# A change to a kernel

A Trainium2 kernel in raw Bass. Each change is traced through the code before it is run; then its result is given, and at the end why.

## The inputs

From the reference program:

~~~python
kernel_name = 'mk_prb_d2_jaxref_r8_92b0a2'
~~~

The reference program's inputs, by name, type and shape:

~~~text
L0_attn_x: float32 [1, 2048, 128]
L0_attn_norm_weight: float32 [128]
L0_attn_Wk: float32 [64, 128]
L0_attn_Wv: float32 [128, 128]
L0_attn_Wq: float32 [64, 128]
L0_attn_eta: float32 [64]
L0_attn_Wout: float32 [128, 128]
L0_ffn_w_gate: float32 [128, 16]
L0_ffn_w_noise: float32 [128, 16]
L0_ffn_W1: float32 [16, 128, 256]
L0_ffn_b1: float32 [16, 256]
L0_ffn_W2: float32 [16, 256, 128]
L0_ffn_b2: float32 [16, 128]
L1_attn_wq: float32 [1, 128, 128]
L1_attn_wk: float32 [1, 128, 128]
L1_attn_wv: float32 [1, 128, 128]
L1_attn_wo: float32 [128, 128]
L1_ffn_w1_w: float32 [512, 128]
L1_ffn_w1_s: float32 [512]
L1_ffn_w2_w: float32 [512, 128]
L1_ffn_w2_s: float32 [512]
L1_ffn_h1_w: float32 [512, 512]
L1_ffn_h1_s: float32 [512]
L1_ffn_h2_w: float32 [512, 512]
L1_ffn_h2_s: float32 [512]
L1_ffn_w3_w: float32 [128, 512]
L1_ffn_w3_s: float32 [128]
~~~

## The kernel

This version passes the check below. Parts that the changes do not touch are left out, as marked.

~~~python
from contextlib import ExitStack
import numpy as np
import concourse.bass as bass
from concourse import mybir
ALU = mybir.AluOpType
ACT = mybir.ActivationFunctionType
AX = mybir.AxisListType
F32 = mybir.dt.float32
I32 = mybir.dt.int32
F16, BF16 = mybir.dt.float16, mybir.dt.bfloat16
P = 128
T, D = 2048, 128
NT = T // P
F = 64
HALF = 16
S = T // HALF
L = 2 * HALF
W = S
# ... lines 19 to 21 left out
BANK = 512
# ... lines 23 to 32 left out
C_ID, C_CAUSAL, C_ONES, C_END = 0, 128, 256, 384
PAD = 32
RW = PAD + L + 4
R_G, R_T, R_X, R_Q, R_SQ, R_CD, R_D, R_C, R_R, R_B, R_S, R_P, R_E = 0, 1, 2, 4, 5, 6, 7, 9, 10, 12, 13, 16, 17
STEP = 3
SCAN = R_E + 1
FAR = 13
FAR_BANK = 4
# ... lines 41 to 48 stand in the diff
def shape_constants():
    c = np.zeros((P, C_END), np.float32)
    i = np.arange(P)
    c[:, C_ID:C_ID + P] = np.eye(P)
    c[:, C_CAUSAL:C_CAUSAL + P] = np.where(i[None, :] > i[:, None], -1e30, 0.0)
    c[:, C_ONES:C_ONES + P] = 1.0
    return c
# ... lines 56 to 58 left out
    def did(self, instruction):
        instruction.then_inc(self.semaphore, 1)
        self.n += 1
        return self.n
    def need(self, n):
        self.engine.wait_ge(self.semaphore, n + self.offset)
def program(nc, a, out):
    with ExitStack() as ctx:
        def sb(name, shape, dt=F32):
            return ctx.enter_context(nc.sbuf_tensor(name, shape, dt))
        def sem(name):
            return ctx.enter_context(nc.semaphore(name))
        x = sb("x", [P, NT, D])
        xn = sb("xn", [P, NT, D])
        xT = sb("xT", [P, T])
        con = sb("con", [P, C_END])
        ident = con[:, C_ID:C_ID + P]
        ones = con[:, C_ONES:C_ONES + P]
# ... lines 77 to 83 left out
        w2e = sb("w2e", [P, 2, D])
        b1e = sb("b1e", [P, 2])
        b2e = sb("b2e", [1, D])
        st = sb("st", [P, NT, 6])
        mv = sb("mv", [P, NT, 2])
        lnt = sb("lnt", [P, 7, NT])
# ... lines 90 to 93 left out
        arena = sb("arena", [P, 45000])
# ... lines 95 to 103 left out
        HT = take(2 * T).rearrange("p (h t) -> p h t", h=2)
# ... lines 105 to 114 left out
        QT, QE = take(T // 2), take(T // 2)
# ... lines 116 to 118 left out
        CC = take(3 * (L + 1) * L).rearrange("p (q j t) -> p q j t", q=3, j=L + 1)
        g_at = at[0]
        Crf = take(L * 4 * L)
# ... lines 122 to 125 left out
        Y = Yf.rearrange("p (l t) -> p l t", l=L)
        STf = take(SCAN * RW)
        ST = STf.rearrange("p (r t) -> p r t", t=RW)
        lane = take(10 * L).rearrange("p (r t) -> p r t", t=L)
        VB, MM, KD, FD, M2, MR, MZ, WJ, T0, T1 = range(10)
        VS = take(2 * L).rearrange("p (r t) -> p r t", r=2)
        VJ, SB = VS[:, 0, :], VS[:, 1, :]
        SG = take(L * SCAN).rearrange("p (j k) -> p j k", k=SCAN)
        HS = take(L + 1)
        AL = take(L)
# ... lines 136 to 149 left out
        OJF = [take((L - 1 - j) * HALF).rearrange("p (l t) -> p l t", t=HALF) for j in range(FAR, HALF)]
        GA, GY = (take(FAR * HALF).rearrange("p (l t) -> p l t", t=HALF) for _ in range(2))
# ... lines 152 to 196 left out
        mxs, nbs, rsum, rinv = (lnt[:, i, :] for i in range(2, 6))
        PS = ctx.enter_context(nc.psum_tensor("PS", [P, 8, BANK], F32))
        flag = sb("flag", [1, 1], I32)
        fits_flag = sb("fits_flag", [1, 1], I32)
        x_in = [sem(f"x_in{c}") for c in range(4)]
        early_in, eta_in, moe_in, late_in = sem("early_in"), sem("eta_in"), sem("moe_in"), sem("late_in")
        dve_order, act_order, pool_order, loop_order = (
            sem(n) for n in ("dve_order", "act_order", "pool_order", "loop_order"))
        var_ready, sd_ready = sem("var_ready"), sem("sd_ready")
        xr_ready, xn_ready, set_once, warm_set = sem("xr_ready"), sem("xn_ready"), sem("set_once"), sem("warm_set")
        xrt_done, xrt_act, xrt_dve = sem("xrt_done"), sem("xrt_act"), sem("xrt_dve")
        k_done, v_done, kphi_act, vx_ready = sem("k_done"), sem("v_done"), sem("kphi_act"), sem("vx_ready")
        vt_act, vt_dve = sem("vt_act"), sem("vt_dve")
        eta_set, k_ready, ku_ready, ku_act = sem("eta_set"), sem("k_ready"), sem("ku_ready"), sem("ku_act")
        vgram_done, vgram_act, gram_done, gram_act, gram_dve, lanes_done, lanes_act = (
            sem(n) for n in ("vgram_done", "vgram_act", "gram_done", "gram_act", "gram_dve", "lanes_done", "lanes_act"))
# ... lines 213 to 221 stand in the diff
        ao_done, x1_ready = sem("ao_done"), sem("x1_ready")
        token_ready, state_ready, pred_done, d2_ready, ss_done, s_ready = (
            sem(n) for n in ("token_ready", "state_ready", "pred_done", "d2_ready", "ss_done", "s_ready"))
        rows_ready, sum_done, sq_rows_ready, sq_done, var_s_ready, sd_s_ready = (
            sem(n) for n in ("rows_ready", "sum_done", "sq_rows_ready", "sq_done", "var_s_ready", "sd_s_ready"))
        gmt_done, gmt_act, gmw_done, gmw_act = (sem(n) for n in ("gmt_done", "gmt_act", "gmw_done", "gmw_act"))
        tab_in, small_in, h_in = sem("tab_in"), sem("small_in"), [sem(f"h_in{i}") for i in range(2)]
        var2_ready, sd2_ready, shift_ready, xn2_act, xn2_dve, xt2_done, xt2_act = (
            sem(n) for n in ("var2_ready", "sd2_ready", "shift_ready", "xn2_act", "xn2_dve", "xt2_done", "xt2_act"))
        wvo_done, wvo_act, turn_done, skip_done, skip_act, rope_dve, turned_dve, turned_pool = (
            sem(n) for n in ("wvo_done", "wvo_act", "turn_done", "skip_done", "skip_act", "rope_dve", "turned_dve", "turned_pool"))
        v1_done, v1_act = sem("v1_done"), sem("v1_act")
        s_done, bias_ready, p_ready, pt_done, pt_act, pv_done, pv_read = (
            sem(n) for n in ("s_done", "bias_ready", "p_ready", "pt_done", "pt_act", "pv_done", "pv_read"))
        z_done, tanh_ready, hA_ready = sem("z_done"), sem("tanh_ready"), sem("hA_ready")
        g1_done, g1_act, g2_done, g2_act, y_done, out_ready = (
            sem(n) for n in ("g1_done", "g1_act", "g2_done", "g2_act", "y_done", "out_ready"))
        scales_ready, mask_act = sem("scales_ready"), sem("mask_act")
        w16_ready, xh_act, xl_ready, gate_high, gate_low, wsq_act, wc_ready, tern_ready, rest_ready, low_ready = (
            sem(n) for n in ("w16_ready", "xh_act", "xl_ready", "gate_high", "gate_low", "wsq_act", "wc_ready", "tern_ready", "rest_ready", "low_ready"))
        sums_ready, sums_done, reach_ready, fits_ready, fits_done, fits_set = (sem(n) for n in ("sums_ready", "sums_done", "reach_ready", "fits_ready", "fits_done", "fits_set"))
        gw_in, gz_done, gt_ready, ga_ready, gh_done, gb_ready, gy_done, gy_read, net_order = (
            sem(n) for n in ("gw_in", "gz_done", "gt_ready", "ga_ready", "gh_done", "gb_ready", "gy_done", "gy_read", "net_order"))
        out_sem = sem("out_sem")
# ... lines 246 to 250 left out
        FULL = 3 * NT // 4
        SCORE_BANK = [gi % (3 if t < FULL else 4) for t in range(NT) for gi, _, _ in groups_of(t)]
# ... lines 253 to 273 left out
        BEHIND_AT = {4: (0,), 5: (1,), 6: (2,), 8: (3,), 9: (4,), 10: (5,)}
# ... lines 275 to 283 left out
        def _(sp):
# ... lines 285 to 290 left out
            sp.dma_start(w2e[:], a["L0_ffn_W2"][EXPERT].rearrange("(k p) o -> p k o", p=P)).then_inc(moe_in, 16)
            sp.dma_start(b1e[:], a["b1_by_partition"][EXPERT]).then_inc(moe_in, 16)
            sp.dma_start(b2e[:], a["L0_ffn_b2"][EXPERT:EXPERT + 1, :]).then_inc(moe_in, 16)
# ... lines 294 to 298 left out
            sp.dma_start(s3, a["L1_ffn_w3_s"].rearrange("(o d) -> o d", o=1).broadcast_to([P, D])).then_inc(small_in, 16)
# ... lines 300 to 302 left out
            sp.wait_ge(x1_ready, 4)
            sp.dma_start(h1S, a["h1_T"]).then_inc(h_in[0], 16)
            sp.wait_ge(turned_dve, 4)
            sp.wait_ge(turned_pool, 4)
            sp.dma_start(h2S, a["h2_T"]).then_inc(h_in[1], 16)
            for c in range(4):
# ... lines 309 to 314 stand in the diff
            with engine.If(agreed == 0):
                run()
        def network_general_path(engine, run):
            engine.wait_ge(fits_set, 1)
            fit = engine.value_load(fits_flag[0:1, 0:1], min_val=0, max_val=1)
            with engine.If(fit == 0):
                run()
        @block.tensor
        def _(pe):
            mm, tr = nc.tensor.matmul, nc.tensor.transpose
            def keep_warm(n, b):
                for _ in range(n):
                    mm(PS[:, b, :], warm[:, 0:P], warm[:, :], start=True, stop=True)
            pe.wait_ge(warm_set, 1)
            keep_warm(9, 7)
            pe.wait_ge(x_in[1], 16)
            keep_warm(4, 7)
            pe.wait_ge(var_ready, 1)
            keep_warm(3, 7)
            pe.wait_ge(early_in, 16 * 4)
            def turned_in(h):
                for n in range(8 * h, 8 * h + 8):
                    pe.wait_ge(xr_ready, n + 1)
                    i = tr(PS[:, n // 4, (n % 4) * P:(n % 4 + 1) * P], XR[:, n, :], ident)
# ... lines 339 to 402 left out
            i.then_inc(q_done, 1)
            pe.wait_ge(xn_ready, NT)
            for n in range(NT):
# ... lines 406 to 408 left out
                if n % 4 == 3:
                    i.then_inc(xnt_done, 1)
# ... lines 411 to 414 left out
            mm(PS[0:L, 7, F + 2 * D:F + 2 * D + 1], lane[:, MM, :], con[:, C_ID + LAST:C_ID + LAST + 1], start=True, stop=True).then_inc(last_done, 1)
            keep_warm(8, 6)
            pe.wait_ge(moe_in, 64)
            for h in range(2):
                for ch in range(4):
                    if h == 0:
                        pe.wait_ge(xnt_act, ch + 1)
                    if (h, ch) == (0, 0):
                        pe.wait_ge(qphi_act, 2)
# ... lines 424 to 426 left out
            def behind(k):
                sh = con[:, C_ID + 1:C_ID + 1 + P]
                b = BEHIND_BANK[k]
                if k == 0:
                    pe.wait_ge(tables_ready, 1)
                if k == 2:
                    pe.wait_ge(sb_ready, 1)
                if k == 3:
                    pe.wait_ge(near_ready, 1)
                if k >= 3:
                    pe.wait_ge(behind_act, (1, 2, 6)[k - 3])
# ... lines 438 to 440 left out
                elif k == 2:
                    n = HALF * HALF
                    mm(PS[:, b, 0:n], sh, CC[:, 0, 1:HALF + 1, 0:HALF], start=True, stop=True)
                    mm(PS[:, b, n:n + HALF], sh, ST[:, R_G, PAD:PAD + HALF], start=True, stop=True)
                    mm(PS[:, b, n + HALF:n + 4 * HALF], sh, ST[:, R_CD:R_B + 1:STEP, PAD:PAD + HALF], start=True, stop=True)
                    i = mm(PS[:, b, n + 4 * HALF:n + 6 * HALF], sh, VS[:, :, 0:HALF], start=True, stop=True)
                else:
                    n0 = BANK * (k - 3)
# ... lines 449 to 472 stand in the diff
                        h0 = F * (c % 2)
                        i = mm(PS[:, c, k * P:(k + 1) * P], QT[h0:h0 + F, (4 * two + k) * P:(4 * two + k + 1) * P], MW[h0:h0 + F, :], start=False, stop=(k == 3))
                        if k == 3:
                            i.then_inc(ao_done, 1)
# ... lines 477 to 487 stand in the diff
            mm(PS[0:L, 5, 0:1], SG[:, :, 1], con[:, C_ID + LAST:C_ID + LAST + 1], start=True, stop=True).then_inc(gcol_done, 1)
            keep_warm(1, 4)
            pe.wait_ge(rh_ready, 1)
            mm(PS[:, 6, HALF:HALF + 1], con[:, C_ID + LAST:C_ID + LAST + 1].broadcast_to([P, P]), rh[:, 1:2], start=True, stop=True).then_inc(rhb_done, 1)
            pe.wait_ge(c0_ready, 1)
            mm(PS[0:W - 1, 5, HALF:2 * HALF], con[0:W, C_ID + 1:C_ID + W], c0, start=True, stop=True).then_inc(shift_done, 1)
# ... lines 494 to 497 left out
            keep_warm(1, 4)
            pe.wait_ge(agree_ready, 1)
            mm(PS[0:1, 5, 1:2], agree[0:W - 1, :], con[0:W - 1, C_ONES:C_ONES + 1], start=True, stop=True).then_inc(count_done, 1)
            def general():
# ... lines 502 to 511 left out
                    mm(PS[:, 7, 1:2], ones[0:F, :], r2, start=True, stop=True).then_inc(sq_done, 1)
                pe.wait_ge(state_ready, T + 1)
                tr(PS[:, 4, 0:F], MS, con[0:F, C_ID:C_ID + F]).then_inc(gmt_done, 1)
                pe.wait_ge(gmt_act, 1)
                mm(PS[0:F, 7, 0:D], MT, woutT[:, :], start=True, stop=True).then_inc(gmw_done, 1)
                pe.wait_ge(gmw_act, 2)
                for c in range(4):
# ... lines 519 to 524 stand in the diff
                memory_output(two, 0, 4)
            keep_warm(4, 4)
            general_path(pe, general)
            keep_warm(2, 4)
            def normed(c):
                b = 4 * ((c + 1) % 2)
                pe.wait_ge(xn2_act, 2 * c + 2)
# ... lines 532 to 534 left out
                for n in range(4 * c, 4 * c + 4):
                    i = tr(PS[:, b, (n % 4) * P:(n % 4 + 1) * P], xn[:, n, :], ident)
# ... lines 537 to 686 left out
        def _(act):
            f = nc.scalar.activation
            o = Order(act, act_order)
            act.dma_start(con[:], a["shape_constants"]).then_inc(early_in, 16)
            act.dma_start(wkT[:], a["WkT"]).then_inc(early_in, 16)
            act.dma_start(wvT[:], a["WvT"]).then_inc(early_in, 16)
            def deviations_in(h):
                act.wait_ge(var_ready, h + 1)
                f(lnt[:, 0:2, 8 * h:8 * h + 8], lnt[:, 0:2, 8 * h:8 * h + 8], ACT.Sqrt).then_inc(sd_ready, 1)
            def values_out(ch):
                act.wait_ge(v_done, ch + 1)
                f(VT[:, ch * BANK:(ch + 1) * BANK], bank(ch), ACT.Copy).then_inc(vt_act, 1)
            def values_gram(r):
                b, s0, cnt = V_RUNS[r]
                act.wait_ge(vgram_done, r + 1)
                f(G[2 * L:3 * L, :, s0:s0 + cnt].rearrange("p j s -> p s j"), PS[0:L, b, 0:cnt * (HALF + 1)].rearrange("p (s j) -> p s j", s=cnt),
                  ACT.Copy).then_inc(vgram_act, 1)
            deviations_in(0)
            act.wait_ge(early_in, 16 * 4)
            for b in range(2):
                act.wait_ge(xrt_done, b + 1)
                f(xrT[:, b * BANK:(b + 1) * BANK], bank(b), ACT.Copy, scale=normw[:, 0:1]).then_inc(xrt_act, 1)
# ... lines 709 to 712 left out
            def keys(g):
# ... lines 714 to 716 left out
                f(e, e, ACT.Exp, scale=-1.0).then_inc(kphi_act, 1)
            def scaled_keys(g):
# ... lines 719 to 722 left out
                f(KU[:, c0:c1, 1, 0:HALF], KU[:, c0:c1, 0, 0:HALF], ACT.Copy, scale=etac[:, 0:1]).then_inc(ku_act, 1)
                f(KU[:, c0:c1 - 1, 1, HALF:L], KU[:, c0 + 1:c1, 0, 0:HALF], ACT.Copy, scale=etac[:, 0:1]).then_inc(ku_act, 1)
            def next_keys(h, g):
                c = K2 * (g + h)
                h0, h1 = slice(F * h, F * h + F), slice(F * (1 - h), F * (1 - h) + F)
                f(KU[h0, K2 * (g + 1) - 1, 0, HALF:L], KU[h1, c, 0, 0:HALF], ACT.Copy).then_inc(ku_act, 1)
                f(KU[h0, K2 * (g + 1) - 1, 1, HALF:L], KU[h1, c, 0, 0:HALF], ACT.Copy, scale=etac[h1, 0:1]).then_inc(ku_act, 1)
# ... lines 730 to 736 left out
            f(xrT[:, 2 * BANK:3 * BANK], bank(2), ACT.Copy, scale=normw[:, 0:1]).then_inc(xrt_act, 1)
# ... lines 738 to 750 left out
            for b, (r0, cnt) in enumerate(LANE_RUNS):
                act.wait_ge(lanes_done, b + 1)
                f(CC[:, 0:3, r0:r0 + cnt, :], PS[0:W, b, 0:cnt * 3 * L].rearrange("p (j q t) -> p q j t", q=3, t=L), ACT.Copy).then_inc(lanes_act, 1)
            zq = PS[:, 4:6, :].rearrange("p b c -> p (b c)")
            act.wait_ge(q_done, 1)
            f(QT, zq, ACT.Relu).then_inc(qphi_act, 1)
            n = o.did(f(QE, zq, ACT.Relu, scale=-1.0))
            o.need(n)
            f(QE, QE, ACT.Exp, scale=-1.0).then_inc(qphi_act, 1)
            def surprise(j):
                return SG[:, j, 1:SCAN:STEP]
            act.wait_ge(set_once, SET)
            act.wait_ge(lanes_act, 1)
            f(surprise(0), CC[:, 2, 1, 0:1].broadcast_to([W, SCAN // STEP]), ACT.Sqrt).then_inc(g_ready, 1)
            for ch in range(4):
                act.wait_ge(xnt_done, ch + 1)
                f(xT[:, ch * BANK:(ch + 1) * BANK], bank(ch), ACT.Copy).then_inc(xnt_act, 1)
            act.wait_ge(last_done, 2)
            f(U_LAST, PS[0:L, 7, 0:F], ACT.Copy).then_inc(last_act, 1)
            f(VW, PS[0:L, 7, F:F + D], ACT.Copy).then_inc(last_act, 1)
            f(WSUM, PS[0:L, 7, F + D:F + 2 * D], ACT.Copy).then_inc(last_act, 1)
            f(negm, PS[0:L, 7, F + 2 * D:F + 2 * D + 1], ACT.Copy, scale=-1.0).then_inc(last_act, 1)
# ... lines 773 to 778 stand in the diff
            def behind(k):
                act.wait_ge(behind_done, k + 1)
                b = BEHIND_BANK[k]
                if k < 2:
                    j0, j1 = ((0, 10), (10, HALF))[k]
                    f(Cr[:, HALF + j0:HALF + j1, 1:4, HALF:L], PS[:, b, 0:(j1 - j0) * 3 * HALF].rearrange("p (j r c) -> p j r c", r=3, c=HALF), ACT.Copy).then_inc(behind_act, 1)
                elif k == 2:
                    n = HALF * HALF
                    f(CC[:, 0, HALF + 1:L + 1, HALF:L], PS[:, b, 0:n].rearrange("p (j t) -> p j t", t=HALF), ACT.Copy).then_inc(behind_act, 1)
                    f(ST[:, R_G, PAD + HALF:PAD + L], PS[:, b, n:n + HALF], ACT.Copy).then_inc(behind_act, 1)
                    f(ST[:, R_CD:R_B + 1:STEP, PAD + HALF:PAD + L], PS[:, b, n + HALF:n + 4 * HALF].rearrange("p (r t) -> p r t", r=3), ACT.Copy).then_inc(behind_act, 1)
                    f(VS[:, :, HALF:L], PS[:, b, n + 4 * HALF:n + 6 * HALF].rearrange("p (r t) -> p r t", r=2), ACT.Copy).then_inc(behind_act, 1)
                else:
                    n0 = BANK * (k - 3)
                    n1 = min(n0 + BANK, NEAR)
                    f(OJN[1][:, n0:n1], PS[:, b, 0:n1 - n0], ACT.Copy).then_inc(behind_act, 1)
            for j in range(L):
                def of_scan(r):
                    c = PAD + j + 1 + 2 * (r - R_P)
                    return ST[:, R_P, c:c + 1]
                act.wait_ge(scan_ready, j + 1)
                f(HS[:, j + 1:j + 2], of_scan(R_E), ACT.Sqrt).then_inc(h_ready, 1)
                if j < L - 1:
                    f(ST[:, R_E, PAD + j + 1:PAD + j + 2], of_scan(R_E), ACT.Copy, scale=EPS_LN)
                    act.wait_ge(alpha_ready, j + 1)
                    act.wait_ge(h_ready, j + 1)
                    f(surprise(j + 1), HS[:, j + 1:j + 2].broadcast_to([W, SCAN // STEP]), ACT.Sqrt,
                      scale=of_scan(R_D), bias=AL[:, j:j + 1]).then_inc(g_ready, 1)
# ... lines 807 to 820 stand in the diff
            f(rhb, PS[:, 6, HALF:HALF + 1], ACT.Copy).then_inc(rhb_act, 1)
            act.wait_ge(mw_done, 1)
            act.wait_ge(rhb_act, 1)
            for h0 in (0, F):
                f(MW[h0:h0 + F, :], PS[0:F, 7, 0:D], ACT.Copy, scale=rhb[0:F, :]).then_inc(mw_act, 1)
            def general():
                with act.Fori(0, T) as t:
# ... lines 828 to 832 left out
                f(MT, PS[:, 4, 0:F], ACT.Copy).then_inc(gmt_act, 1)
                act.wait_ge(gmw_done, 1)
                for h0 in (0, F):
                    f(MW[h0:h0 + F, :], PS[0:F, 7, 0:D], ACT.Copy).then_inc(gmw_act, 1)
                act.wait_ge(ao_done, 8)
            general_path(act, general)
            def first_block(b):
                act.wait_ge(ao_done, b + 1)
                f(x[:, 4 * b:4 * b + 4, :].rearrange("p n d -> p (n d)"), bank(b), ACT.Copy).then_inc(x1_ready, 1)
            def deviations(c):
                piece = slice(4 * c, 4 * c + 4)
                act.wait_ge(var2_ready, c + 1)
                f(lnt[:, 1, piece], lnt[:, 0, piece], ACT.Sqrt).then_inc(sd2_ready, 1)
            def normed(c):
                act.wait_ge(x1_ready, max(c + 1, 2))
                act.wait_ge(shift_ready, c + 1)
                for n in range(4 * c, 4 * c + 2):
                    f(xn[:, n, :], x[:, n, :], ACT.Identity, scale=lnt[:, 1, n:n + 1], bias=lnt[:, 6, n:n + 1]).then_inc(xn2_act, 1)
            def transposed(c):
                act.wait_ge(xt2_done, c + 1)
                f(xT[:, c * BANK:(c + 1) * BANK], bank(4 * ((c + 1) % 2)), ACT.Copy).then_inc(xt2_act, 1)
            def high(c):
                f(xH[:, c * BANK:(c + 1) * BANK], xT[:, c * BANK:(c + 1) * BANK], ACT.Copy).then_inc(xh_act, 1)
# ... lines 856 to 871 left out
            for c in range(4):
# ... lines 873 to 875 left out
                f(qT1[0:ROT, cols], PS[0:ROT, b + 1, :], ACT.Copy).then_inc(skip_act, 1)
                f(kT1[0:ROT, cols], PS[ROT:P, b + 1, :], ACT.Copy).then_inc(skip_act, 1)
                if c == 0:
                    transposed(3)
                if c == 2:
                    act.wait_ge(xt2_act, 1)
                    high(0)
                    f(ident_b, ident, ACT.Copy).then_inc(mask_act, 1)
                    f(causal_b, con[:, C_CAUSAL:C_CAUSAL + P], ACT.Copy).then_inc(mask_act, 1)
            act.wait_ge(v1_act, 2)
            for c in range(2, 4):
                act.wait_ge(v1_done, c + 1)
                f(V1[:, 4 * c:4 * c + 4, :].rearrange("p n d -> p (n d)"), bank((4, 0, 5, 1)[c]), ACT.Copy).then_inc(v1_act, 1)
# ... lines 889 to 891 left out
            def tanh(u):
# ... lines 893 to 897 left out
                f(TH[u % 3], PS[:, GATE_BANK[u], 0:ZC], ACT.Tanh, scale=s1h[:, u % HT4:u % HT4 + 1]).then_inc(tanh_ready, 1)
            def weights(i):
# ... lines 900 to 908 left out
                f(WC[i % NWC], w, ACT.Square).then_inc(wsq_act, 1)
                if i >= 2:
# ... lines 911 to 913 left out
                    f(wH, w, ACT.Copy).then_inc(w16_ready, 1)
                    f(wL, w, ACT.Copy, scale=1.0 / LOW).then_inc(w16_ready, 1)
            def turned_back(t):
                for gi, c, cnt in groups_of(t):
                    act.wait_ge(pt_done, gi + 1)
                    f(PT[t % 2][:, c * P:(c + cnt) * P], PS[:, 4 + gi % 2, 0:cnt * P], ACT.Copy).then_inc(pt_act, 1)
                    yield
            for t in range(NT + 1):
# ... lines 922 to 926 left out
                if t < NT:
# ... lines 928 to 930 left out
                    for k, (gi, c, cnt) in enumerate(groups_of(t)):
                        if k >= 1:
                            next(copies, None)
                        f(Pr[t % 2][:, c * P:(c + cnt) * P], PS[:, SCORE_BANK[gi], 0:cnt * P], ACT.Exp,
                          scale=1.0 / D, bias=nbs[:, t:t + 1], accum_out=rsums[:, gi:gi + 1]).then_inc(p_ready, 1)
                for _ in copies:
                    pass
                for u in GATE_EARLY[t]:
                    if u < ACT_HIGH:
                        act.wait_ge(hA_ready, u + 1)
                        f(hAH[:, u % HT4, u // HT4 * ZC:(u // HT4 + 1) * ZC], ZA[u % NZ], ACT.Copy).then_inc(gate_high, 1)
# ... lines 942 to 945 left out
            for layer, (s_, done, read) in enumerate(((sh1, g1_done, g1_act), (sh2, g2_done, g2_act))):
# ... lines 947 to 949 left out
                for u in range(4 * HT4):
# ... lines 951 to 955 left out
                    f(FP[u % 4], bank(u % 8), ACT.Gelu, scale=s_[:, u % HT4:u % HT4 + 1])
                    f(high, bank(u % 8), ACT.Gelu, scale=s_[:, u % HT4:u % HT4 + 1]).then_inc(read, 1)
            def network():
                with act.Fori(0, 4) as c:
                    for m in range(HT4):
                        act.wait_ge(gz_done, c * HT4 + m + 1)
                        f(gT[:, m, :], bank(m), ACT.Tanh, scale=s1h[:, m:m + 1]).then_inc(gt_ready, 1)
                    for i, (b0, dst, s_) in enumerate(((0, gB, sh1), (4, gC, sh2))):
                        for m in range(HT4):
                            act.wait_ge(gh_done, c * 2 * HT4 + i * HT4 + m + 1)
                            f(dst[:, m, :], bank(b0 + m), ACT.Gelu, scale=s_[:, m:m + 1]).then_inc(gb_ready, 1)
            network_general_path(act, network)
        @block.gpsimd
        def _(pool):
            tt = nc.gpsimd.tensor_tensor
# ... lines 971 to 975 left out
            nc.gpsimd.memset(SG, 0.0).then_inc(set_once, 1)
            nc.gpsimd.memset(STf, 0.0).then_inc(set_once, 1)
            nc.gpsimd.memset(Crf, 0.0).then_inc(set_once, 1)
            nc.gpsimd.memset(Yf, 0.0).then_inc(set_once, 1)
            pool.wait_ge(set_once, 11)
            nc.gpsimd.memset(SG[:, :, 2:SCAN:STEP], 1.0).then_inc(set_once, 1)
            nc.gpsimd.memset(SG[:, :, 3:R_E:12], 1.0).then_inc(set_once, 1)
            nc.gpsimd.memset(ST[:, R_E, PAD:PAD + 1], EPS_LN).then_inc(set_once, 1)
# ... lines 984 to 995 stand in the diff
            o.need(o.did(nc.gpsimd.memset(low_scale, LOW)))
            pool.wait_ge(small_in, 16 * 13)
            pool.wait_ge(x1_ready, 4)
            for wH, wL, w in ((w1H, w1L, w1T), (w2H, w2L, w2T)):
                nc.gpsimd.tensor_copy(wH, w).then_inc(w16_ready, 1)
                nc.gpsimd.tensor_scalar(wL, w, 1.0 / LOW, None, ALU.mult).then_inc(w16_ready, 1)
            pool.wait_ge(w16_ready, 4)
            for c in range(4):
                cols = slice(c * BANK, (c + 1) * BANK)
                pool.wait_ge(rope_dve, 2 * c + 2)
                tt(kT1[ROT:P, cols], TURN[c % 2][ROT:P, 0, :], TURN[c % 2][ROT:P, 1, :], ALU.add).then_inc(turned_pool, 1)
            for c in range(4):
                cols = slice(c * BANK, (c + 1) * BANK)
# ... lines 1009 to 1011 left out
            def gate_parts(u):
                m, c = u % HT4, u // HT4
                cols = slice(c * ZC, (c + 1) * ZC)
# ... lines 1015 to 1018 left out
            def weights(i):
                pool.wait_ge(wsq_act, i + 1)
                o.need(o.did(tt(WC[i % NWC], WC[i % NWC], weights_of(i), ALU.mult)))
                tt(WC[i % NWC], WC[i % NWC], weights_of(i), ALU.subtract).then_inc(wc_ready, 1)
            for t in range(NT):
# ... lines 1024 to 1037 left out
        def _(dve):
# ... lines 1039 to 1041 left out
            R = [lane[:, i, :] for i in range(10)]
# ... lines 1043 to 1048 left out
            def variances_in(h):
# ... lines 1050 to 1054 left out
                v.tensor_scalar(lnt[:, 1, 8 * h:8 * h + 8], mv[:, 8 * h:8 * h + 8, 1], 1.0 + EPS_RMS, EPS_RMS * EPS_LN, ALU.mult, ALU.add).then_inc(var_ready, 1)
            def rms_normed(h):
# ... lines 1057 to 1059 left out
                for n in range(8 * h, 8 * h + 8):
                    v.tensor_scalar(XR[:, n, :], x[:, n, :], mv[:, n, 0:1], lnt[:, 1, n:n + 1], ALU.subtract, ALU.mult).then_inc(xr_ready, 1)
# ... lines 1062 to 1082 left out
            def keys(g):
# ... lines 1084 to 1086 left out
                v.scalar_tensor_tensor(out=KU[:, c0:c1, 0, 0:HALF], in0=z, scalar=0.0, in1=KE[:, c0 * HALF:c1 * HALF].rearrange("p (c i) -> p c i", i=HALF),
                                       op0=ALU.max, op1=ALU.add).then_inc(k_ready, 1)
# ... lines 1089 to 1094 left out
                for h in range(2):
                    h0 = slice(F * h, F * h + F)
# ... lines 1097 to 1101 left out
            for n in range(NT):
                v.tensor_scalar(xn[:, n, :], x[:, n, :], mv[:, n, 0:1], lnt[:, 0, n:n + 1], ALU.subtract, ALU.mult).then_inc(xn_ready, 1)
# ... lines 1104 to 1106 left out
                for h in range(2):
                    i = v.tensor_copy(*gram_lanes(r, h))
                i.then_inc(gram_dve, 1)
            aT, bT, V = (CC[:, q, 1:HALF + 1, :] for q in range(3))
            KAP, FUS, Dv = (CC[:, q, 0, :] for q in range(3))
            SQUARE = [W, HALF, L]
            def outer(dst, rows, columns):
# ... lines 1114 to 1121 stand in the diff
            did(v.tensor_tensor(R[FD], FUS, Dv, ALU.mult))
            did(v.tensor_tensor(R[KD], KAP, Dv, ALU.mult))
            did(v.tensor_scalar(R[WJ], Dv, float(1.0 / np.sqrt(D)), None, ALU.mult))
            last()
            v.tensor_scalar(R[MM], R[FD], 1.0 / N, None, ALU.mult).then_inc(mrow_ready, 1)
            did(v.tensor_scalar(R[MZ], R[FD], float(np.sqrt(D)) / N, None, ALU.mult))
            did(v.tensor_scalar(R[M2], R[FD], 2.0 / N, None, ALU.mult))
            did(v.tensor_scalar(R[MR], R[FD], -2.0 / N / N, None, ALU.mult))
            did(outer(O1, Dv, R[VB]))
            need(o.n - 1)
            did(outer(O2, R[M2], R[KD]))
            did(outer(O3, R[MR], R[FD]))
            did(outer(O4, R[MZ], KAP))
# ... lines 1135 to 1137 left out
            ab = did(v.tensor_tensor(TA, aT, V, ALU.mult))
            vc = did(v.scalar_tensor_tensor(out=VC, in0=V, scalar=2.0, in1=O1, op0=ALU.mult, op1=ALU.subtract))
            bv = did(v.tensor_tensor(TB, bT, V, ALU.mult))
            aw = did(v.tensor_tensor(TC, aT, R[WJ][:, 0:HALF].unsqueeze(2).broadcast_to(SQUARE), ALU.mult))
            did(v.tensor_copy(VJ[:, 0:HALF], diagonal(2)))
            need(vc)
            half = did(v.tensor_scalar(vc_diagonal, vc_diagonal, 0.5, None, ALU.mult))
            square = did(v.tensor_tensor(R[T1][:, 0:HALF], diagonal(0, 1), diagonal(0, 1), ALU.mult))
            did(v.scalar_tensor_tensor(out=Cr[:, 0:HALF, 1, 0:L - 1], in0=TA[:, :, 1:L], scalar=-2.0, in1=O2[:, :, 1:L], op0=ALU.mult, op1=ALU.add))
            need(bv)
            c1_ = did(v.scalar_tensor_tensor(out=Cr[:, 0:HALF, 3, :], in0=TB, scalar=2.0 / N, in1=O3, op0=ALU.mult, op1=ALU.add))
            need(aw)
# ... lines 1150 to 1164 stand in the diff
                i = v.tensor_tensor(near(0, j), VC[:, j, j:HALF - 1].unsqueeze(2).broadcast_to(sh), aT[:, j, j + 2:HALF].unsqueeze(1).broadcast_to(sh), ALU.mult)
                (i.then_inc(near_ready, 1) if j == HALF - 3 else did(i))
            def far_shape(j):
                return [W, L - 1 - j, HALF]
            def far_factors(j):
# ... lines 1170 to 1175 stand in the diff
                dve.wait_ge(qphi_act, 2)
                for q in pieces:
                    part = slice(q * P, (q + 1) * P)
                    v.tensor_tensor(QT[:, part], QT[:, part], QE[:, part], ALU.add).then_inc(q_ready, 1)
            formed = added = o.n
            for j in range(L):
                sg = SG[:, j, 1:2]
# ... lines 1183 to 1185 left out
                end = HALF if j < FAR else L
                def of_scan(r):
                    c = PAD + j + 1 + 2 * (r - R_P)
                    return ST[:, R_P, c:c + 1]
                def near_pairs():
                    tail = (j // HALF + 1) * HALF
                    later = Y[:, j:tail - 1, j + 2:tail]
                    return did(v.scalar_tensor_tensor(out=later, in0=near(j // HALF, jb), scalar=sg, in1=later, op0=ALU.mult, op1=ALU.add))
                def row_of_squares():
                    need(added)
                    return did(v.tensor_tensor(Cr[:, j, 0, j + 1:end - 1], CC[:, 0, j + 1, j + 2:end], Y[:, j, j + 2:end], ALU.mult))
# ... lines 1197 to 1210 stand in the diff
                    break
                if j < FAR and end - j - 2 > 0:
# ... lines 1213 to 1236 stand in the diff
                    need(gy)
                    formed = did(v.tensor_reduce(ST[:, R_Q, PAD + HALF - 1:PAD + L - 1], GY.rearrange("p l t -> p t l"), AX.X, ALU.add))
                    diagonal_term()
                need(formed)
                rows = ST[:, R_Q:R_S + 1:STEP, PAD + j + 1:PAD + L]
                formed = did(v.scalar_tensor_tensor(out=rows, in0=Cr[:, j, :, j + 1:L], scalar=sg, in1=rows, op0=ALU.mult, op1=ALU.add))
                if n > 0 and j != FAR:
                    diagonal_term()
                if j < FAR:
                    if j >= N_FP:
                        dve.wait_ge(far_done, j - N_FP + 1)
                    vc_, a_ = far_factors(j)
                    v.scalar_tensor_tensor(out=FPf[j % N_FP][:, 0:(L - 1 - j) * HALF].rearrange("p (l t) -> p l t", t=HALF), in0=vc_, scalar=sg, in1=a_,
                                           op0=ALU.mult, op1=ALU.mult).then_inc(fp_ready, 1)
# ... lines 1251 to 1256 stand in the diff
            dve.wait_ge(h_ready, L)
            v.reciprocal(rh, HS[:, HALF:L + 1:HALF]).then_inc(rh_ready, 1)
            last()
            dve.wait_ge(rh_ready, 1)
            dve.wait_ge(sb_ready, 1)
            v.scalar_tensor_tensor(out=c0, in0=SG[:, 0:HALF, 1], scalar=rh[:, 0:1], in1=SB[:, 0:HALF], op0=ALU.mult, op1=ALU.mult).then_inc(c0_ready, 1)
            v.tensor_scalar(UW, U_LAST, gcol, None, ALU.mult).then_inc(uw_ready, 1)
            v.tensor_scalar(WM, con[0:L, C_ONES:C_ONES + F], gcol, negm, ALU.mult, ALU.mult).then_inc(uw_ready, 1)
            cc = did(v.scalar_tensor_tensor(out=c1, in0=SG[:, :, 1], scalar=rh[:, 1:2], in1=SB, op0=ALU.mult, op1=ALU.mult))
            need(cc)
            dve.wait_ge(shift_done, 1)
            did(v.tensor_tensor(c1[0:W - 1, HALF:L], c1[0:W - 1, HALF:L], PS[0:W - 1, 5, HALF:2 * HALF], ALU.subtract))
            last()
            did(v.tensor_reduce(bound, c1, AX.X, ALU.add, apply_absolute_value=True))
# ... lines 1271 to 1273 left out
            v.tensor_scalar(flag[:, :], PS[0:1, 5, 1:2], W - 1.5, None, ALU.is_ge).then_inc(flag_set, 1)
            def general():
# ... lines 1276 to 1284 left out
                with dve.Fori(0, T) as t:
# ... lines 1286 to 1290 left out
                    v.tensor_scalar(DIAG, ident, vt, None, ALU.mult).then_inc(token_ready, 1)
# ... lines 1292 to 1300 left out
                    v.tensor_reduce(rs, MS, AX.X, ALU.add).then_inc(rows_ready, 1)
# ... lines 1302 to 1306 left out
                    v.tensor_tensor_reduce(out=MQ, in0=MS, in1=MS, scale=1.0, scalar=0.0, op0=ALU.mult, op1=ALU.add, accum_out=r2).then_inc(sq_rows_ready, 1)
                    dve.wait_ge(sq_done, t + 1)
                    v.tensor_scalar(var, PS[0:F, 7, 1:2], 1.0 / N, EPS_LN, ALU.mult, ALU.add).then_inc(var_s_ready, 1)
# ... lines 1310 to 1326 left out
            def variances(c):
# ... lines 1328 to 1331 left out
                v.tensor_scalar(lnt[:, 0, 4 * c:4 * c + 4], mv[:, 4 * c:4 * c + 4, 1], EPS_LN, None, ALU.add).then_inc(var2_ready, 1)
            def shifts(c):
# ... lines 1334 to 1336 left out
                v.scalar_tensor_tensor(out=lnt[:, 6, piece], in0=mv[:, piece, 0], scalar=-1.0, in1=lnt[:, 1, piece], op0=ALU.mult, op1=ALU.mult).then_inc(shift_ready, 1)
            def normed(c):
                dve.wait_ge(x1_ready, max(c + 1, 2))
                for n in range(4 * c + 2, 4 * c + 4):
                    v.tensor_scalar(xn[:, n, :], x[:, n, :], mv[:, n, 0:1], lnt[:, 1, n:n + 1], ALU.subtract, ALU.mult).then_inc(xn2_dve, 1)
# ... lines 1342 to 1352 left out
            v.tensor_reduce(sums[:, 0:1], s12a, AX.X, ALU.add, apply_absolute_value=True).then_inc(sums_ready, 1)
            v.tensor_reduce(sums[:, 1:2], sh1, AX.X, ALU.add, apply_absolute_value=True).then_inc(sums_ready, 1)
            dve.wait_ge(tab_in, 32)
            for c in range(4):
# ... lines 1357 to 1366 left out
                v.tensor_tensor(qT1[ROT:P, cols], TURN[c % 2][0:ROT, 0, :], TURN[c % 2][0:ROT, 1, :], ALU.add).then_inc(turned_dve, 1)
# ... lines 1368 to 1496 left out
~~~

## The check

Each version is built for the chip and then run in the instruction-level simulator with its race detector on. The run must end, and the outputs must be finite and agree with the reference within bounds. A version can fail by a data race, a semaphore race, a deadlock, NaN or inf, wrong values, a read of memory that it has not written, or a refusal by the build. The simulator fills memory that was never written with NaN and refuses most reads of bytes that still belong to an earlier tile.

## Change 1, to the kernel above

~~~diff
--- before.py
+++ after.py
@@ -41,8 +41,9 @@
 N_FP = 3
 EH_LATE = 5
 SB_AT = 3
-Q_AT = 21
-EO_AT = (14, 18, 21, 24)
+Q_AT = 16
+EO_AT = (14, 17, 21)
+EO_EARLY = {7: (0, 1), FAR - 1: (1, 7)}
 SET = 14
 ACT_HIGH = 12
 WT_TILE = 9
@@ -213,9 +214,9 @@
         xnt_done, xnt_act, eh_done, eh_act = (sem(n) for n in ("xnt_done", "xnt_act", "eh_done", "eh_act"))
         q_done, qphi_act, q_ready = sem("q_done"), sem("qphi_act"), sem("q_ready")
         last_done, last_act, mrow_ready = (sem(n) for n in ("last_done", "last_act", "mrow_ready"))
-        b_ready, sb_ready, tables_ready, near_ready = (sem(n) for n in ("b_ready", "sb_ready", "tables_ready", "near_ready"))
+        sb_ready, tables_ready, near_ready = (sem(n) for n in ("sb_ready", "tables_ready", "near_ready"))
         scan_ready, h_ready, alpha_ready, g_ready = (sem(n) for n in ("scan_ready", "h_ready", "alpha_ready", "g_ready"))
-        fp_ready, far_done, xs_ready, behind_done, behind_act = (sem(n) for n in ("fp_ready", "far_done", "xs_ready", "behind_done", "behind_act"))
+        fp_ready, far_done, behind_done, behind_act = (sem(n) for n in ("fp_ready", "far_done", "behind_done", "behind_act"))
         gcol_done, rh_ready, rhb_done, rhb_act, uw_ready, mw_done, mw_act = (
             sem(n) for n in ("gcol_done", "rh_ready", "rhb_done", "rhb_act", "uw_ready", "mw_done", "mw_act"))
         c0_ready, shift_done, agree_ready, count_done, flag_set = (sem(n) for n in ("c0_ready", "shift_done", "agree_ready", "count_done", "flag_set"))
@@ -309,6 +310,9 @@
                 sp.wait_ge(out_ready, c + 1)
                 sp.dma_start(out_dram[:, 4 * c:4 * c + 4, :], fin[:, 4 * c:4 * c + 4, :]).then_inc(out_sem, 16)
             sp.wait_ge(out_sem, 64)
+        def of_tables(r):
+            return Crf[:, r * L:r * L + (HALF - 1) * (4 * L + 1) + 1:4 * L + 1]
+        STATICS = 8
         def general_path(engine, run):
             engine.wait_ge(flag_set, 1)
             agreed = engine.value_load(flag[0:1, 0:1], min_val=0, max_val=1)
@@ -449,24 +453,31 @@
                     n1 = min(n0 + BANK, NEAR)
                     i = mm(PS[:, b, 0:n1 - n0], sh, OJN[0][:, n0:n1], start=True, stop=True)
                 i.then_inc(behind_done, 1)
+            def expert_output(c, first=0, end=7):
+                whole = PS[:, c, :]
+                for part in range(first, end):
+                    if part == 0:
+                        mm(whole, ident, x[:, 4 * c:4 * c + 4, :].rearrange("p n d -> p (n d)"), start=True, stop=False)
+                    elif part == 1:
+                        mm(whole, ident, xn[:, 4 * c:4 * c + 4, :].rearrange("p n d -> p (n d)"), start=False, stop=False)
+                    elif part == 2:
+                        mm(whole, con[0:1, C_ONES:C_ONES + P], b2e[0:1, :].unsqueeze(1).broadcast_to([1, 4, D]), start=False, stop=False)
+                    else:
+                        n = 4 * c + part - 3
+                        for h in range(2):
+                            mm(PS[:, c, (n % 4) * P:(n % 4 + 1) * P], HT[:, h, n * P:(n + 1) * P], w2e[:, h, :], start=False, stop=False)
             pe.wait_ge(eh_act, 4)
             for j in range(FAR):
                 pe.wait_ge(fp_ready, j + 1)
                 mm(PS[:, FAR_BANK, j * HALF:(L - 1) * HALF], ident, FPf[j % N_FP][:, 0:(L - 1 - j) * HALF], start=(j == 0), stop=(j == FAR - 1)).then_inc(far_done, 1)
                 for k in BEHIND_AT.get(j, ()):
                     behind(k)
+                if j in EO_EARLY:
+                    pe.wait_ge(eh_act, 8)
+                    expert_output(0, *EO_EARLY[j])
             pe.wait_ge(small_in, 16 * 13)
             pe.wait_ge(behind_act, 9)
             mm(PS[:, 7, 0:D], wvT2, wo, start=True, stop=True).then_inc(wvo_done, 1)
-            pe.wait_ge(eh_act, 8)
-            def expert_output(c):
-                whole = PS[:, c, :]
-                pe.wait_ge(xs_ready, 4 * c + 4)
-                mm(whole, ident, xn[:, 4 * c:4 * c + 4, :].rearrange("p n d -> p (n d)"), start=True, stop=False)
-                mm(whole, con[0:1, C_ONES:C_ONES + P], b2e[0:1, :].unsqueeze(1).broadcast_to([1, 4, D]), start=False, stop=False)
-                for n in range(4 * c, 4 * c + 4):
-                    for h in range(2):
-                        mm(PS[:, c, (n % 4) * P:(n % 4 + 1) * P], HT[:, h, n * P:(n + 1) * P], w2e[:, h, :], start=False, stop=False)
             def memory_output(two, first, end):
                 for k in range(first, end):
                     for c in (2 * two, 2 * two + 1):
@@ -477,11 +488,7 @@
             for j in range(FAR + 1, L):
                 pe.wait_ge(scan_ready, j + 1)
                 if j in EO_AT:
-                    expert_output(EO_AT.index(j))
-                    if j == EO_AT[0]:
-                        pe.wait_ge(qphi_act, 2)
-                        mm(PS[:, 6, :], ident, QT[:, BANK:2 * BANK], start=True, stop=False)
-                        mm(PS[:, 6, :], ident, QE[:, BANK:2 * BANK], start=False, stop=True).then_inc(q_done, 1)
+                    expert_output(EO_AT.index(j) + 1)
                 elif EO_AT[-1] + 4 < j < L - 1:
                     keep_warm(4, 4)
             pe.wait_ge(g_ready, L)
@@ -519,6 +526,7 @@
                     expert_output(c)
                 for two in range(2):
                     memory_output(two, 0, 4)
+            keep_warm(1, 4)
             pe.wait_ge(mw_act, 2)
             pe.wait_ge(q_ready, 8)
             for two in range(2):
@@ -773,6 +781,13 @@
             def hidden(h, ch):
                 act.wait_ge(eh_done, 4 * h + ch + 1)
                 f(HT[:, h, ch * BANK:(ch + 1) * BANK], bank((4, 0)[h] + ch), ACT.Relu, bias=b1e[:, h:h + 1]).then_inc(eh_act, 1)
+            act.wait_ge(tables_ready, 1)
+            o.did(f(lane[:, VB, 0:HALF], of_tables(2), ACT.Square))
+            o.did(f(ST[:, R_C, PAD:PAD + HALF], of_tables(2), ACT.Copy, scale=2.0))
+            o.did(f(ST[:, R_B, PAD:PAD + HALF], of_tables(3), ACT.Copy, scale=0.5))
+            o.did(f(ST[:, R_CD, PAD:PAD + HALF], of_tables(1), ACT.Copy))
+            n = o.did(f(lane[:, T0, 0:HALF], of_tables(3), ACT.Relu, scale=0.5))
+            assert n == STATICS
             act.wait_ge(moe_in, 64)
             for u in range(8 - EH_LATE):
                 hidden(u // 4, u % 4)
@@ -807,14 +822,10 @@
                 if j < EH_LATE:
                     hidden((8 - EH_LATE + j) // 4, (8 - EH_LATE + j) % 4)
                 if j == SB_AT:
-                    act.wait_ge(b_ready, 1)
+                    act.wait_ge(act_order, STATICS)
                     f(SB[:, 0:HALF], lane[:, T0, 0:HALF], ACT.Sqrt).then_inc(sb_ready, 1)
-                for k in BEHIND_AT.get(j - 1, ()):
+                for k in BEHIND_AT.get(j - 2, ()):
                     behind(k)
-                if Q_AT <= j < Q_AT + 4:
-                    part = slice((j - Q_AT) * P, (j - Q_AT + 1) * P)
-                    act.wait_ge(q_done, 2)
-                    f(QT[:, BANK + part.start:BANK + part.stop], PS[:, 6, part], ACT.Copy).then_inc(q_ready, 1)
             act.wait_ge(wvo_done, 1)
             f(WVO, PS[:, 7, 0:D], ACT.Copy).then_inc(wvo_act, 1)
             act.wait_ge(rhb_done, 1)
@@ -984,12 +995,6 @@
             for ch in range(4):
                 values_in(pool, ch)
                 nc.gpsimd.tensor_copy(VX[:, 32 * ch:32 * ch + 32, 0:HALF], VT[:, ch * BANK:(ch + 1) * BANK].rearrange("p (s i) -> p s i", i=HALF)).then_inc(vx_ready, 1)
-            pool.wait_ge(xn_ready, NT)
-            o.did(nc.gpsimd.tensor_scalar(lnt[:, 2, :], lnt[:, 0, :], 1.0, None, ALU.add))
-            o.need(o.did(tt(lnt[:, 3, :], mv[:, :, 0], lnt[:, 0, :], ALU.mult)))
-            for n in range(NT):
-                pool.wait_ge(xnt_done, n // 4 + 1)
-                nc.gpsimd.tensor_scalar(xn[:, n, :], x[:, n, :], lnt[:, 2, n:n + 1], lnt[:, 3, n:n + 1], ALU.mult, ALU.subtract).then_inc(xs_ready, 1)
             def low_part(low, value, high, rest, cols):
                 o.need(o.did(tt(rest, value, high, ALU.subtract)))
                 return tt(low, rest, low_scale.broadcast_to([P, cols]), ALU.mult)
@@ -1114,8 +1119,6 @@
                 return v.tensor_tensor(dst, rows[:, 0:HALF].unsqueeze(2).broadcast_to(SQUARE), columns.unsqueeze(1).broadcast_to(SQUARE), ALU.mult)
             def diagonal(q, right=0):
                 return CC[:, q, 1:L + 1, :].rearrange("p j t -> p (j t)")[:, right:right + (HALF - 1) * (L + 1) + 1:L + 1]
-            def of_tables(r):
-                return Crf[:, r * L:r * L + (HALF - 1) * (4 * L + 1) + 1:4 * L + 1]
             vc_diagonal = VC.rearrange("p j t -> p (j t)")[:, 0:(HALF - 1) * (L + 1) + 1:L + 1]
             dve.wait_ge(lanes_act, 1)
             did(v.tensor_scalar(R[VB], Dv, 2.0 / D, None, ALU.mult))
@@ -1150,15 +1153,6 @@
             v.tensor_tensor(Cr[:, 0:HALF, 2, 0:L - 1], TC[:, :, 1:L], O4[:, :, 1:L], ALU.subtract).then_inc(tables_ready, 1)
             need(c1_)
             did(v.tensor_tensor(R[T1][:, 0:HALF], R[T1][:, 0:HALF], vc_diagonal, ALU.mult))
-            did(v.tensor_scalar(ST[:, R_B, PAD:PAD + HALF], of_tables(3), 0.5, None, ALU.mult))
-            did(v.tensor_copy(ST[:, R_CD, PAD:PAD + HALF], of_tables(1)))
-            dve.wait_ge(tables_ready, 1)
-            did(v.tensor_tensor(R[VB][:, 0:HALF], of_tables(2), of_tables(2), ALU.mult))
-            did(v.tensor_scalar(ST[:, R_C, PAD:PAD + HALF], of_tables(2), 2.0, None, ALU.mult))
-            v.tensor_scalar(R[T0][:, 0:HALF], of_tables(3), 0.5, 0.0, ALU.mult, ALU.max).then_inc(b_ready, 1)
-            need(o.n - 1)
-            did(v.tensor_tensor(ST[:, R_G, PAD:PAD + HALF], R[T1][:, 0:HALF], R[VB][:, 0:HALF], ALU.add))
-            statics = o.n
             for j in range(HALF - 2):
                 n = HALF - 2 - j
                 sh = [W, n + 1, n]
@@ -1170,6 +1164,8 @@
                 return VC[:, j, j:L - 1].unsqueeze(2).broadcast_to(far_shape(j)), aT[:, j, HALF:L].unsqueeze(1).broadcast_to(far_shape(j))
             for j in range(FAR, HALF):
                 did(v.tensor_tensor(OJF[j - FAR], *far_factors(j), ALU.mult))
+            dve.wait_ge(act_order, STATICS)
+            did(v.tensor_tensor(ST[:, R_G, PAD:PAD + HALF], R[T1][:, 0:HALF], R[VB][:, 0:HALF], ALU.add))
             dve.wait_ge(near_ready, 1)
             last()
             def query_sums(*pieces):
@@ -1197,14 +1193,16 @@
                 def diagonal_term():
                     need(added)
                     did(v.tensor_tensor(ST[:, R_T, PAD + j + 1:PAD + j + 2], CC[:, 0, j + 2, j + 2:j + 3], Y[:, j + 1, j + 2:j + 3], ALU.mult))
-                ready = max(formed, added)
-                dve.wait_ge(g_ready, j + 1)
                 if j == HALF:
                     dve.wait_ge(behind_act, 9)
                 if j < FAR:
                     need(added)
+                    dve.wait_ge(g_ready, j + 1)
                     added = near_pairs()
-                need(ready)
+                    need(formed)
+                else:
+                    need(max(formed, added))
+                    dve.wait_ge(g_ready, j + 1)
                 c = PAD + j + 1 - 2 * R_P
                 v.tensor_tensor_scan(ST[:, R_P, c:c + 2 * SCAN - 1:2], SG[:, j, :], ST[:, :, PAD + j], 0.0, ALU.mult, ALU.add).then_inc(scan_ready, 1)
                 if j == L - 1:
@@ -1213,24 +1211,21 @@
                     formed = row_of_squares()
                 if j >= FAR and nb > 0:
                     added = near_pairs()
-                dve.wait_ge(scan_ready, j + 1)
+                if FAR < j < HALF:
+                    later = Y[:, j:L - 1, HALF:L]
+                    added = did(v.scalar_tensor_tensor(out=later, in0=OJF[j - FAR], scalar=sg, in1=later, op0=ALU.mult, op1=ALU.add))
                 if j == HALF - 1:
                     dve.wait_ge(behind_act, 6)
+                dve.wait_ge(scan_ready, j + 1)
                 v.scalar_tensor_tensor(out=AL[:, j:j + 1], in0=of_scan(R_E), scalar=VJ[:, j + 1:j + 2], in1=of_scan(R_SQ), op0=ALU.mult, op1=ALU.add).then_inc(alpha_ready, 1)
-                if FAR <= j < HALF:
-                    later = Y[:, j:L - 1, HALF:L]
-                    if j == FAR:
-                        ga = did(v.tensor_tensor(GA, aT[:, 0:FAR, HALF:L], SG[:, 0:FAR, 1:2].broadcast_to([W, FAR, HALF]), ALU.mult))
-                        query_sums(0, 1)
-                        dve.wait_ge(far_done, FAR)
-                        far_sums = PS[:, FAR_BANK, 0:(L - 1) * HALF].rearrange("p (l t) -> p l t", t=HALF)
-                        added = did(v.scalar_tensor_tensor(out=later, in0=OJF[0], scalar=sg, in1=far_sums[:, FAR:L - 1, :], op0=ALU.mult, op1=ALU.add))
-                        need(ga)
-                        gy = did(v.tensor_tensor(GY, GA, far_sums[:, 0:FAR, :], ALU.mult))
-                    else:
-                        need(added)
-                        added = did(v.scalar_tensor_tensor(out=later, in0=OJF[j - FAR], scalar=sg, in1=later, op0=ALU.mult, op1=ALU.add))
-                        query_sums(j - FAR + 1)
+                if j == FAR:
+                    ga = did(v.tensor_tensor(GA, aT[:, 0:FAR, HALF:L], SG[:, 0:FAR, 1:2].broadcast_to([W, FAR, HALF]), ALU.mult))
+                    query_sums(0, 1)
+                    dve.wait_ge(far_done, FAR)
+                    far_sums = PS[:, FAR_BANK, 0:(L - 1) * HALF].rearrange("p (l t) -> p l t", t=HALF)
+                    added = did(v.scalar_tensor_tensor(out=Y[:, j:L - 1, HALF:L], in0=OJF[0], scalar=sg, in1=far_sums[:, FAR:L - 1, :], op0=ALU.mult, op1=ALU.add))
+                    need(ga)
+                    gy = did(v.tensor_tensor(GY, GA, far_sums[:, 0:FAR, :], ALU.mult))
                 if j >= FAR and end - j - 2 > 0:
                     formed = row_of_squares()
                 if j == FAR:
@@ -1251,6 +1246,8 @@
                 need(formed)
                 formed = did(v.tensor_tensor(ST[:, R_X:R_SQ + 1:STEP, PAD + j + 1], ST[:, R_R, PAD + j + 1:PAD + j + 2].broadcast_to([W, 2]),
                                              ST[:, R_C:R_R + 1, PAD + j + 1], ALU.mult))
+                if Q_AT <= j < Q_AT + 6:
+                    query_sums(j - Q_AT + 2)
             dve.wait_ge(gcol_done, 1)
             dve.wait_ge(last_act, 4)
             did(v.tensor_copy(gcol, PS[0:L, 5, 0:1]))
~~~

### Trace

1. Hunks in order.
 - Constants: `Q_AT` 21→16, `EO_AT` = (14, 17, 21), new `EO_EARLY`.
 - Semaphores `b_ready` and `xs_ready` removed.
 - `of_tables` moves outward; `STATICS = 8` is new.
 - PE: `expert_output` is split into parts reading `x`, `xn`, `b2e`, `HT`; bank 0 opens at j=7 and continues at j=12; the QT+QE sum in bank 6 is gone; one `keep_warm(1, 4)` is added.
 - ACT: five static row operations on `lane[VB]`, `lane[T0]`, ST rows C, B, CD; `behind` at j-2; QT copies removed.
 - Pool: the rewrite of `xn` is removed.
 - DVE: static operations removed; the R_G sum moves behind the OJF products; waits reordered; query sums at j=16..21.

2. Expert sum. The old Pool value was x*(r+1) - mean*r = x + xn. The new parts 0 and 1 add `x` and `xn` through `ident`, part 2 adds the bias, parts 3..6 give n = 4c..4c+3. For c=0 the calls are (0,1) and (1,7), all seven parts once. For j=14, 17, 21 the index gives c=1, 2, 3. PE has passed `pe.wait_ge(xn_ready, NT)`, which also follows the loads of `x`. `first_block` overwrites `x` only after `ao_done`. The values and the writers close.

3. Is bank 0 free at j=7? `hidden` reads banks 4..7 for h=0 and 0..3 for h=1. The last `hidden` is issued at ACT j=4, and PE waits `eh_act` 8 before opening bank 0. `BEHIND_BANK` is left out. Its reuse waits (1, 2, 6) pair k=3,4,5 with k=0,1,2, while k=0..2 carry no printed wait on `eh_act` 8, which fits banks outside 0..3. Nothing printed puts another group in bank 0 between j=7 and j=12. By the Trainium skill's PSUM page, a `first_mm` clears bits only in its own bank, so groups in other banks do not disturb this one.

4. ACT `behind` at j-2 runs k=0..5 at j=6, 7, 8, 10, 11, 12. PE at j=8 needs `behind_act` 1 (ACT j=6), at j=9 needs 2 (j=7), at j=10 needs 6 (k=2 adds four, j=8). DVE needs 6 at j=15 and 9 at j=16; the total 9 arrives at ACT j=12. ACT at j=12 needs only PE's j=10 work, which needs `fp_ready` 11. No cycle.

5. Query sums: pieces 0,1 at j=13 and j-Q_AT+2 = 2..7 at j=16..21, eight increments of `q_ready`. T//2 = 1024 = 8*128, so all of QT is covered. PE waits for 8. `q_done` is now waited for only at 1. Closed as far as printed; later use of QE's arena bytes is left out.

6. ACT static operations. `of_tables(r)` is element r*L + j*(4L+1), that is Cr[j, r, j]. ACT waits `tables_ready`, the same signal PE's tables path waits for before using these rows, and `need(aw)` before it covers `c1_` or an earlier count on one increasing semaphore. `c1_` is issued before the `tables_ready` instruction; `aw` is counted before `c1_`. Is the read of row 3 ordered, then?

7. In the passing version PE's `behind(0)` waits only for `tables_ready`, and ACT's copy of its output fills rows 1:4; the read itself is left out, so row 3 is not decided there. The increment rides a later instruction of the same DVE queue. The skill calls that queue strict FIFO, so completion of the later instruction plausibly covers `c1_`. No finding is rested on it. The earlier ST memsets are covered by `act.wait_ge(set_once, SET)`. Square, Copy times 2, Copy times 0.5, Copy and Relu at 0.5 match the removed arithmetic. The assert needs three earlier `o.did` on ACT; one is printed and the rest are left out.

8. `dve.wait_ge(act_order, STATICS)`: all increments come from ACT in its queue, the eighth being the T0 operation, after VB. VB, C, B and CD are ordered before DVE. PE's `behind(2)` waits `sb_ready`, whose instruction follows ACT's own wait for 8. Closed.

9. The R_G sum has another input: `R[T1][:, 0:HALF]`. Its writer is DVE's `did(v.tensor_tensor(R[T1][:, 0:HALF], R[T1][:, 0:HALF], vc_diagonal, ALU.mult))`, right after `need(c1_)`. The old code had `need(o.n - 1)` in front of the sum, a count above T1's. That line is removed. Does another wait take its place?

10. Count from the T1 write to the read. The line numbers are consecutive here: the T1 product, then the near loop (14 products, 13 with `did`, the last with `near_ready`), then three OJF products, then `dve.wait_ge(act_order, STATICS)`, then the sum. There is no `need` or `last()` between. `dve.wait_ge(near_ready, 1)` and `last()` come after the sum. ACT's chain starts from `tables_ready`, incremented before the T1 product is issued, so `act_order` 8 says nothing about T1.

11. Is DVE program order enough? The vector page of the Trainium skill says the DRAIN does not make a same-engine read-after-write safe, though it also measured that one intervening operation removes the stale read. Seventeen products intervene, so silicon would likely give right values. The check has a race detector. The kernel waits even over intervening instructions: old `need(o.n - 1)` covered VB with the R_C and T0 operations between it and the reader, and `dve.wait_ge(tables_ready, 1)` waited for DVE's own instruction. This T1 pair has no semaphore edge at all.

12. Loop reorder. For j<13, `need(added)`, `g_ready`, near pairs, `need(formed)`, then scan: both earlier counts are waited. At j=14 `need(max(formed, added))` covers the Y write of j=13, and the OJF update writes columns 16:32. `row_of_squares` waits the new `added`. At j=15, the same, and `VJ[:, 16:17]` is behind `behind_act` 6. At j=13 `need(ga)` stays. Closed.

13. `keep_warm(1, 4)` writes bank 4; `far_sums` was read at j=13 and general's use of bank 4 lies before it in PE order. ACT's read of it for MT precedes `gmt_act`, which PE waited for. Pool's `low_scale` memset now comes earlier; its placement is left out.

14. Weighing. The loops, the sums and the semaphore counts of the new schedule close. What remains is the T1 product read by the moved R_G sum with its covering wait deleted, the same on every schedule. The many instructions between make wrong values unlikely, so the expected report is a race on `lane[T1]`. The doubt is whether the detector accepts queue order over seventeen intervening products.

Verdict before the run: it fails with a data race (chance of passing: 35 in 100).

### Result

The version failed with a data race.

~~~text
RaceCondition: Single-core race (core 0)
READ(arena) without proper synchronization with prior op WRITE(arena) which is DVE instruction #114, but this READ is only synchronized with DVE instructions through #113.
Prior Instruction I-3368 : DVE TensorTensor wait:S[dve_order]>=57 out=[dt.float32@arena_set+38256:[[45000, 128], [1, 16]]] in=[dt.float32@arena_set+38256:[[45000, 128], [1, 16]], dt.float32@arena_set+31624:[[45000, 128], [33, 16]]] op=AluOpType.mult  update:S[dve_order]++1
Current Instruction I-3387 : DVE TensorTensor wait:S[act_order]>=8 out=[dt.float32@arena_set+36776:[[45000, 128], [1, 16]]] in=[dt.float32@arena_set+38256:[[45000, 128], [1, 16]], dt.float32@arena_set+37968:[[45000, 128], [1, 16]]] op=AluOpType.add  update:S[dve_order]++1
~~~

## Trying a fix

Steps 9 to 11 found this. I-3368 is the `R[T1]` product, DVE #114, and I-3387 is the moved `R_G` sum; both name offset 38256. The sum's only wait, `act_order` 8, reaches DVE #113. A wait on the product's own count is needed.

~~~diff
--- before.py
+++ after.py
@@ -1153,5 +1153,5 @@
             v.tensor_tensor(Cr[:, 0:HALF, 2, 0:L - 1], TC[:, :, 1:L], O4[:, :, 1:L], ALU.subtract).then_inc(tables_ready, 1)
             need(c1_)
-            did(v.tensor_tensor(R[T1][:, 0:HALF], R[T1][:, 0:HALF], vc_diagonal, ALU.mult))
+            t1_formed = did(v.tensor_tensor(R[T1][:, 0:HALF], R[T1][:, 0:HALF], vc_diagonal, ALU.mult))
             for j in range(HALF - 2):
                 n = HALF - 2 - j
@@ -1166,4 +1166,5 @@
                 did(v.tensor_tensor(OJF[j - FAR], *far_factors(j), ALU.mult))
             dve.wait_ge(act_order, STATICS)
+            need(t1_formed)
             did(v.tensor_tensor(ST[:, R_G, PAD:PAD + HALF], R[T1][:, 0:HALF], R[VB][:, 0:HALF], ALU.add))
             dve.wait_ge(near_ready, 1)
~~~

The sum now waits for the `dve_order` count that the product itself raises, while `act_order` still covers `R[VB]`. The wait adds no increment, so every count and the assert stay, and the product is already queued ahead, so no cycle arises. The remaining risk is a second fault behind the first, likely in left-out arena overlaps or in the earlier `low_scale` memset; the printed loop waits close. Chance of passing: 83 in 100.

The patched version passed the check.

The pass confirms the edge that the cause names and bears out the forecast that no second fault stood behind it; it proves no single hunk alone, and the patched version was not run on a chip. The patch cures the fault with one wait on the product's count. It gives up only the sum's freedom to start before that product completes; no part of the change is taken back, and no other printed place needs the mend.

## Why change 1 failed

Rule of the check: a DVE read needs a wait, direct or through another engine, that covers the DVE write, or an explicit drain between them; other DVE work queued between them is not enough. Before the change `need(o.n - 1)` protected these lines. It was aimed at VB's count, which lies above T1's on the same `dve_order`, so it covered both operands of the sum. The new wait on ACT replaces it for VB alone.

On a chip, 14 near products and 3 OJF products stand between the two. The vector page warns that queue order with no semaphore leaves a same-engine read-after-write unsafe, but measured on trn2 that one intervening DVE op removes the stale read. By that measurement only the checker objects; this kernel on a chip is not run.

The trace in hindsight. Steps 9 and 10 decided it, and their counts hold. Step 13 has one false part: it puts general's use of bank 4 before the new `keep_warm(1, 4)` in PE order. `general` is only defined above that line and is run later, by `general_path(pe, general)` after `keep_warm(4, 4)`, so its bank 4 work and the `gmt_act` wait come after the new line. The conclusion that the new line is harmless stands, since `far_sums` was read at j=13 and general's bank 4 work follows in PE order. Step 6 first leaned on `need(aw)` and withdrew it in its own last sentences.

The message settles step 14's doubt: distance in the queue does not satisfy the detector. Its wording "through" also supports step 7, since a wait met by a later DVE instruction covers earlier ones, `c1_` included. Step 3 guessed at `BEHIND_BANK`, and steps 5, 7 and 13 rested partly on left-out lines. The patched version's pass shows that none of these places fails the check.

To carry over. When one operand's producer moves to another engine and a same-engine `need` is replaced by a wait on that engine, list every operand the old count covered, and check how far back the new engine's own starting signal reaches.
